# A change to a kernel

A Trainium2 kernel in raw Bass. Each change is traced through the code before it is run; then its result is given, and at the end why.

## The kernel

This version passes the check below. Parts that the changes do not touch are left out, as marked.

~~~python
from contextlib import ExitStack
import numpy as np
import concourse.bass as bass
from concourse import mybir
ALU = mybir.AluOpType
ACT = mybir.ActivationFunctionType
F32 = mybir.dt.float32
F32R = mybir.dt.float32r
P = 128
NB = 2
SEQ = 4096
D = 256
DI = 512
H = 8
HD = DI // H
NS = 128
# ... lines 17 to 19 left out
KI = DI // P
MC = CONV // P
# ... lines 22 to 27 left out
GROUP = 256
CH = GROUP // P
STEPS = SEQ // GROUP
MGROUP = 512
MT = MGROUP // P
MSTEPS = SEQ // MGROUP
# ... lines 34 to 40 stand in the diff
ROWS = NE * CAP + NE * P
TILES = NB * SEQ // P
BLOCKS = NB * SEQ * TOPK // P + NE
PAIRS = BLOCKS // 2
# ... lines 45 to 49 left out
def build(nc, t, x2_dram, h_dram, h2_dram, par_dram, cs_dram, xs_dram, ys_dram, out):
    ctx = ExitStack()
    def sb(name, shape, dt=F32):
        return ctx.enter_context(nc.sbuf_tensor(name, shape, dt))
# ... lines 54 to 62 left out
    with ctx:
        bank = [ctx.enter_context(nc.psum_tensor(f"bank{n}", [P, 512], F32)) for n in range(8)]
        mod = [sb(f"mod{b}", [P, 4, KD]) for b in range(NB)]
        gate_b_row = [sb(f"gb_row{b}", [P, D]) for b in range(NB)]
        ident = sb("ident", [P, P])
        minus_half = sb("minus_half", [P, MT])
        gate_ln = sb("gate_ln", [P, NB, 2, D])
# ... lines 70 to 79 left out
        mixer(nc, sem, taken, clear_semaphores, tables, t, mod, gate_b_row, gate_ln, ident, minus_half, bank, run, h_dram, h2_dram, par_dram,
# ... lines 81 to 83 left out
        with sparse:
            blocks(nc, sem, ident, bank, wh, wl, rows_at, weights_at, xs_dram, ys_dram, x2, x2_dram)
        combine(nc, sem, gate_b_row, ident, bank, sh, sl, x2, h2_dram, x2_dram, ys_dram, out)
def split3(pe, out, a_hi, a_lo, b_hi, b_lo, start, stop):
    pe.matmul(out, a_hi, b_hi, start=start, stop=False, skip_group_check=True)
    pe.matmul(out, a_hi, b_lo, start=False, stop=False, skip_group_check=True)
# ... lines 90 to 96 stand in the diff
    GROUPS = NB * MSTEPS
    CHUNKS = SEQ // P
    ALL = CHUNKS * H
    ROWS_DT = MSTEPS * H
# ... lines 101 to 104 left out
    with ExitStack() as ctx:
        def sb(name, shape, dt=F32):
            return ctx.enter_context(nc.sbuf_tensor(name, shape, dt))
# ... lines 108 to 113 left out
        pos = sb("pos", [P, 2, D])
        mag = sb("mag", [P, 2, D])
        lnw = sb("lnw", [P, 2, D])
# ... lines 117 to 125 stand in the diff
        head = sb("head", [EROWS, H, P])
        x = [sb(f"px{n}", [P, MT, D]) for n in range(XBUF)]
        st = two("pst", [P, MT, 6])
        mv = two("pmv", [P, MT, 2])
        rs = two("prs", [P, MT])
        shift = two("pshift", [P, MT - BY_DVE])
        hT = [sb(f"phT{n}", [P, KD, MGROUP]) for n in range(HBUF)]
        dt_rows = two("dt_rows", [ROWS_DT, MGROUP])
        v, size, u, s, s2, acc, dt, a = (two(f"dt_{n}", [P, ALL]) for n in range(8))
        pars = two("pars", [P, STEPS, PARS, CH * H])
        whole, coarse, fine = v, acc, size
        sums = two("sums", [P, PIECES, ALL // P, P], F32R)
        DT_ROWS = bank[4], bank[5]
        DT = bank[6], bank[0]
        SUM0 = bank[6][:, ALL:2 * ALL], bank[1][:, 0:ALL]
        SUM12 = bank[7], bank[2]
        TURNED = (bank[4], bank[7]), (bank[3], bank[4])
        MOD_COLS = bank[5]
        MOD_ROWS = bank[6:8]
# ... lines 145 to 181 left out
        pieces = [(t["W_in"][:, k, :], win[0][:, k, :], win[1][:, k, :]) for k in range(KD)]
        pieces.append((t["W_out"], wout[0][:, :, :].rearrange("p a b -> p (a b)"),
                       wout[1][:, :, :].rearrange("p a b -> p (a b)")))
# ... lines 185 to 191 stand in the diff
        def rows(dram, n):
            b, j = divmod(n, MSTEPS)
            return dram[b, j * (MT // CH):(j + 1) * (MT // CH)]
        def store_piece(eng, b, p, done):
            ends = cs_dram[b].rearrange("s c h p i -> (s c h) p i")[:, p, :]
            eng.wait_ge(piece_done, PIECES * b + p + 1)
            eng.dma_start(ends.rearrange("(g r) i -> r g i", r=P), sums[b][:, p, :, :].bitcast(F32)).then_inc(done, 16)
        with nc.Block() as block:
            @block.sync
            def _(sp):
# ... lines 202 to 206 left out
                def store(n):
                    sp.wait_ge(hT_done, KD * (n + 1))
                    sp.dma_start(rows(h_dram[0], n).rearrange("s p k t -> p k s t"),
                                 hT[n % HBUF][:, :, :].rearrange("p k (s t) -> p k s t", t=GROUP)
# ... lines 211 to 215 left out
                def first_loads():
# ... lines 217 to 220 left out
                    sp.wait_ge(first_out, 16 * (1 + PIECES))
# ... lines 222 to 234 left out
                sp.dma_start(ident[:, :], t["ident"]).then_inc(ident_in, 16)
                sp.dma_start(lnw[:, :, :], t["ln_wb"]).then_inc(lnw_in, 16)
                for dst, name in consts:
                    sp.dma_start(dst[tuple(slice(None) for _ in dst.shape)], t[name]).then_inc(c_in, 16)
                sp.dma_start(head[:, :, :], t["minus_head"]).then_inc(head_in, 16)
                for n in range(2, XBUF):
                    load(n)
                for n, (src, _, _) in enumerate(pieces):
                    sp.dma_start(raw[n][:, :], src).then_inc(w_in[n], 16)
# ... lines 244 to 256 left out
                sp.wait_ge(c_in, CONSTS + 16 * (1 + 1 + PIECES))
# ... lines 258 to 260 left out
            def _(pe):
                def turn(n):
                    pe.wait_ge(xn_done, n + 1)
                    pe.wait_ge(xn2_done, n + 1)
                    for k in range(KD):
                        if n >= 2:
                            pe.wait_ge(hT_done, KD * (n - 2) + k + 1)
                        for c in range(MT):
                            last = pe.transpose(bank[n % 2 * KD + k][:, c * P:(c + 1) * P],
                                                x[n % XBUF][:, c, k * P:(k + 1) * P], ident[:, :])
                        last.then_inc(xnT_ps, 1)
                def project_dt(n):
                    b, j = divmod(n, MSTEPS)
                    place = slice((MSTEPS - 1 - j) * H, (MSTEPS - 1 - j) * H + ROWS_DT)
                    pe.wait_ge(hT_done, KD * (n + 1))
                    for k in range(KD):
                        last = pe.matmul(DT_ROWS[b][0:ROWS_DT, :], w_dt[:, k, place], hT[n % HBUF][:, k, :],
                                         start=(j == 0 and k == 0), stop=(j == MSTEPS - 1 and k == KD - 1),
                                         skip_group_check=True)
                    last.then_inc(dt_ps, 1)
                def turn_dt(b):
                    pe.wait_ge(taken_rows, b + 1)
                    by_chunk = DT[b][:, 0:ALL].rearrange("p (j c h) -> p j c h", c=MT, h=H)
                    for c in range(MT):
                        last = pe.transpose(by_chunk[:, :, c, :], dt_rows[b][:, c * P:(c + 1) * P],
                                            ident[0:ROWS_DT, 0:ROWS_DT])
                    last.then_inc(dt_turned, 1)
                def sum_up(b):
# ... lines 289 to 295 stand in the diff
                    pe.wait_ge(parts_done, 2 * b + n + 1)
                    if n == 1:
                        pe.wait_ge(ex_done, b + 1)
                    for g in range(ALL // P):
                        last = pe.matmul(TURNED[b][n][:, g * P:(g + 1) * P], part[:, g * P:(g + 1) * P], upto[:, :],
# ... lines 301 to 347 left out
            def _(act):
# ... lines 349 to 364 left out
                def weights_hi(n):
# ... lines 366 to 368 left out
                    act.activation(pieces[n][1], raw[n][:, :], ACT.Copy).then_inc(hi_done, 1)
                def take_rows(b):
                    act.wait_ge(dt_ps, (b + 1) * MSTEPS)
                    act.activation(dt_rows[b][:, :], DT_ROWS[b][0:ROWS_DT, :], ACT.Copy).then_inc(taken_rows, 1)
# ... lines 373 to 375 left out
                def exp_sums(b):
                    act.wait_ge(sums_ps, 2 * b + 2)
                    act.activation(pars[b][:, :, 2, :], SUM12[b][:, 0:ALL].rearrange("p (s c) -> p s c", c=CH * H), ACT.Exp
                                   ).then_inc(pars_done, 1)
                    act.activation(s2[b][:, :], SUM12[b][:, ALL:2 * ALL], ACT.Exp).then_inc(ex_done, 1)
# ... lines 381 to 383 left out
                def pieces_hi(b):
                    for n in range(2):
                        act.wait_ge(turned_ps, 2 * b + n + 1)
                        act.activation(sums[b][:, 2 * n, :, :].rearrange("p g i -> p (g i)"), TURNED[b][n][:, 0:ALL], ACT.Copy
                                       ).then_inc(piece_done, 1)
                        act.wait_ge(piece_done, PIECES * b + 2 * n + 2)
# ... lines 390 to 392 left out
                act.activation(c_wide[:, :, :, :], c_silu[:, :, :].unsqueeze(3).to_broadcast([P, KD, NB, P]),
                               ACT.Copy).then_inc(wide_done, 1)
                normalize(0)
                act.wait_ge(mod_done, 1)
                for n in range(GROUPS):
                    if n + 1 < GROUPS:
                        normalize(n + 1)
# ... lines 400 to 407 stand in the diff
                            act.activation(ends_j[c][PIECES * H:EROWS, :], ones[PIECES * H:EROWS, :], ACT.Copy)
                            last = act.activation(ends_i[c][:, :, :], head[:, :, :], ACT.Copy)
                        last.then_inc(heads_set, 1)
                    if 4 <= n < 4 + len(pieces):
                        weights_hi(n - 4)
                    if n == 8:
# ... lines 414 to 425 left out
                for p in range(2, PIECES):
                    store_piece(act, 1, p, c_in)
            @block.vector
            def _(dve):
# ... lines 430 to 474 left out
                def steps(tile):
                    return tile[:, :].rearrange("p (s c) -> p s c", c=CH * H)
                def argument(b):
                    dve.wait_ge(dt_turned, b + 1)
                    then_wait(dve.tensor_tensor(heads(v[b]), DT[b][:, 0:ALL].rearrange("p (c h) -> p c h", h=H), each(dtb),
# ... lines 480 to 493 left out
                def step_sizes(b):
# ... lines 495 to 499 left out
                    dve.tensor_copy(pars[b][:, :, 0, :], steps(dt[b])).then_inc(pars_done, 1)
# ... lines 501 to 508 left out
                def pieces_lo(b):
                    for n in range(2):
                        dve.wait_ge(piece_done, PIECES * b + 2 * n + 1)
# ... lines 512 to 515 left out
                    dve.tensor_tensor(pars[b][:, :, 3, :], steps(dt[b]), steps(s2[b]), ALU.mult).then_inc(pars_done, 1)
# ... lines 517 to 535 left out
                dve.memset(minus_half[:, :], -0.5).then_inc(half_done, 1)
# ... lines 537 to 573 left out
            def _(pool):
                pool.memset(w_dt[:, :, 0:ROWS_DT - H], 0.0)
                pool.memset(w_dt[:, :, ROWS_DT:], 0.0).then_inc(zeroed, 1)
                pool.wait_ge(half_done, 1)
                for n in range(GROUPS):
                    pool.wait_ge(eps_done, n + 1)
                    pool.tensor_tensor(rs[n % 2][:, :], rs[n % 2][:, :], minus_half[:, :], ALU.pow
                                       ).then_inc(root_done, 1)
                    if n == 2:
                        for b in range(NB):
                            pool.memset(state[b][:, :], 0.0)
                            pool.memset(xc[b][:, :, GROUP:GROUP + TAPS - 1], 0.0)
# ... lines 586 to 590 left out
def mixer(nc, sem, taken, clear_semaphores, tables, t, mod, gate_b_row, gate_ln, ident, minus_half, bank, run, h_dram, h2_dram, par_dram,
          cs_dram, x2_dram, xs_dram):
    with ExitStack() as ctx:
        inner = ctx.enter_context(ExitStack())
        def sb(name, shape, dt=F32):
            return inner.enter_context(nc.sbuf_tensor(name, shape, dt))
        def both(name, shape, dt=F32):
            return [sb(f"{name}{b}", shape, dt) for b in range(NB)]
        def kept(name, shape, dt=F32):
            return ctx.enter_context(nc.sbuf_tensor(name, shape, dt, side="right"))
# ... lines 601 to 603 left out
        def sems(name, per_step=None):
            pair = [sem(f"{name}{b}") for b in range(NB)]
            if per_step:
                counts.extend((s, per_step) for s in pair)
            return pair
# ... lines 609 to 616 stand in the diff
        glub = sb("glub", [P, 2 * KD])
        ones = kept("ones", [P, P])
        earlier = kept("earlier", [P, P])
# ... lines 620 to 635 left out
        tap_done = sems("tap_done", MC * (TAPS - 1))
        xs_done = sems("xs_done", 3)
        xT_ps = sems("xT_ps", CH)
# ... lines 639 to 644 stand in the diff
        xend_done = sems("xend_done", CH)
        yin_ps = sems("yin_ps", CH)
        yst_ps = sems("yst_ps", CH)
# ... lines 648 to 666 left out
        ag_done = sems("ag_done", 1)
        y2_done = sems("y2_done", 1)
        y2T_ps = sems("y2T_ps", 1)
        ln2 = sems("ln2", 3)
        early_counts, counts = counts, []
        kept_semaphores = len(taken)
        ends_j = [sb(f"ends_j{c}", [EROWS, P], F32R) for c in range(CH)]
        par = both("par", [P, PARS, CH, H])
        hT = [[sb(f"hT_{b}{p}", [P, KD, GROUP]) for p in range(2)] for b in range(NB)]
        ends_i = [sb(f"ends_i{c}", [EROWS, H, P], F32R) for c in range(CH)]
# ... lines 677 to 683 stand in the diff
                       ([tiles[1] for tiles in hT], hT_in, par[0], par_in[0], ends_j, [pair[0] for pair in ends_in]),
                       h_dram, par_dram, cs_dram, xs_dram)
        clear_semaphores(kept_semaphores)
# ... lines 687 to 690 left out
        hTh = both("hTh", [P, KD, GROUP], F32R)
        hTl = both("hTl", [P, KD, GROUP], F32R)
        zs = both("zs", [P, CH, DI])
        cv = both("cv", [P, MC, GROUP])
        xdt = both("xdt", [P, CH, DI])
        xend = both("xend", [P, CH, DI])
        bg = both("bg", [P, 2, CH, NS])
        dec = both("dec", [P, CH, H, P])
# ... lines 699 to 701 left out
        yTh = sb("yTh", [P, KI, GROUP], F32R)
        yTl = sb("yTl", [P, KI, GROUP], F32R)
        y1 = both("y1", [P, KD, GROUP])
        y1h = sb("y1h", [P, KD, GROUP], F32R)
        y1l = sb("y1l", [P, KD, GROUP], F32R)
        sg = both_kept("sg", [P, KD, GROUP])
        nmr = both_kept("nmr", [P, CH])
        h2 = [[kept(f"h2_{b}{p}", [P, KD, GROUP]) for p in range(2)] for b in range(NB)]
# ... lines 710 to 769 left out
        hi_done, lo_done, consts, run_done, count_ps, pad_done, cols_done, rows_ready, link, padding0, padding1 = (
            sem("p_" + n) for n in ("hi_done", "lo_done", "consts", "run_done", "count_ps", "pad_done", "cols_done",
# ... lines 772 to 774 left out
        def Q(b, n):
            return bank[4 * b + n]
# ... lines 777 to 810 left out
        def positions(pe, g, p):
# ... lines 812 to 825 left out
            pe.matmul(POS[:, 0:MT * NE].rearrange("p (c e) -> p c e", e=NE), ones[:, :],
                      run[:, :].unsqueeze(1).to_broadcast([P, MT, NE]),
                      start=False, stop=True, skip_group_check=True).then_inc(pos_ps, 1)
# ... lines 829 to 844 left out
        def score_tanh(act, b, g, p):
# ... lines 846 to 848 left out
            act.activation(score[p][:, CH * b:CH * (b + 1), :].rearrange("p c e -> p (c e)"),
                           Q(1 - b, 0)[:, 0:CH * NE], ACT.Tanh, scale=0.5).then_inc(tanh2_done[b], 1)
# ... lines 851 to 957 left out
        with nc.Block() as block:
            @block.sync
            def _(sp):
# ... lines 961 to 1018 left out
                for tile, name in ((first, "block_first"), (pad0, "pad0")):
                    sp.dma_start(tile[:, :], t[name]).then_inc(consts, 16)
                sp.dma_start(pad_ids[:, :, :], t["pads"][0:NE * P, D:RW].rearrange("(e p) r -> p e r", p=P)
                             ).then_inc(consts, 16)
# ... lines 1023 to 1050 left out
            def _(pe):
                def project_xbc(b, i, pair):
# ... lines 1053 to 1062 left out
                    for m in range(2):
                        col = DI + (2 * pair + m) * P
                        for k in range(KD):
                            last = split3(pe, Q(b, pair)[:, m * GROUP:(m + 1) * GROUP],
                                          win[0][:, k, col:col + P], win[1][:, k, col:col + P],
                                          hTh[b][:, k, :], hTl[b][:, k, :], k == 0, k == KD - 1)
                    last.then_inc(xbc_ps[b], 1)
                def project_z(b, i, c):
                    tok = slice(c * P, (c + 1) * P)
                    pe.wait_ge(xc_done[b], 3 * i + c + 1)
                    pe.wait_ge(tap0_done[b], 3 * i + c + 1)
                    for k in range(KD):
                        last = split3(pe, Q(b, c)[:, :], hTh[b][:, k, tok], hTl[b][:, k, tok],
                                      win[0][:, k, 0:DI], win[1][:, k, 0:DI], k == 0, k == KD - 1)
                    last.then_inc(z_ps[b], 1)
                def x_by_token(b, i, c):
                    pe.wait_ge(xs_done[b], 3 * i + 2)
                    pe.wait_ge(zs_done[b], CH * i + c + 1)
                    for m in range(KI):
                        last = pe.transpose(Q(b, c)[:, m * P:(m + 1) * P], cv[b][:, m, c * P:(c + 1) * P],
                                            ident[:, :])
                    last.then_inc(xT_ps[b], 1)
                def b_by_token(b, i):
                    pe.wait_ge(xs_done[b], 3 * i + 3)
                    pe.wait_ge(dec_done[b], CH * i + CH)
                    for c in range(CH):
                        tok = slice(c * P, (c + 1) * P)
# ... lines 1090 to 1096 stand in the diff
                    pe.wait_ge(ends_in[c][b], 32 * (i + 1))
                    if c == 0:
                        pe.wait_ge(xc_done[b], 3 * i + 3)
# ... lines 1100 to 1102 left out
                            pe.wait_ge(rows_done[b], i - 2)
                        if b == 1 and above_zero(i - 1):
                            pe.wait_ge(pos_read, i - 1)
# ... lines 1106 to 1119 stand in the diff
                    pe.wait_ge(xend_done[b], CH * i + c + 1)
                    for m in range(KI):
                        pe.matmul(Q(b, c)[:, m * P:(m + 1) * P], cv[b][:, m, c * P:(c + 1) * P], skip_w[:, m, :],
                                  start=(m == 0), stop=False, skip_group_check=True)
                    pe.wait_ge(w_done[b], CH * i + c + 1)
                    for h in range(H):
                        last = pe.matmul(Q(b, c)[:, h * HD:(h + 1) * HD], dec[b][:, c, h, :],
                                         xdt[b][:, c, h * HD:(h + 1) * HD], start=False, stop=True,
                                         skip_group_check=True)
                    last.then_inc(yin_ps[b], 1)
                def from_state(b, i, c):
                    pe.wait_ge(st_done[b], CH * i + c)
                    if c == 0:
                        pe.wait_ge(btok_done[b], i + 1)
                    else:
                        pe.wait_ge(y1s_done[b], CH * i + c)
                    pe.matmul(Q(b, 2)[:, :], cv[b][:, KI + 1, c * P:(c + 1) * P], state[b][:, :],
                              start=True, stop=True).then_inc(yst_ps[b], 1)
# ... lines 1138 to 1144 stand in the diff
                    pe.wait_ge(yn_done[b], CH * i + c + 1)
                    pe.wait_ge(y2s_done[b], CH * i + c + 1)
                    for m in range(KI):
                        last = pe.transpose(Q(b, c)[:, m * P:(m + 1) * P], yy[b][:, c, m * P:(m + 1) * P],
                                            ident[:, :])
                    last.then_inc(yT_ps[b], 1)
                def project_out(b, i):
# ... lines 1152 to 1154 left out
                    for m in range(KD):
                        for k in range(KI):
                            last = split3(pe, Q(b, 2)[:, m * GROUP:(m + 1) * GROUP],
                                          wout[0][:, k, m * P:(m + 1) * P], wout[1][:, k, m * P:(m + 1) * P],
                                          yTh[:, k, :], yTl[:, k, :], k == 0, k == KI - 1)
                    last.then_inc(o_ps[b], 1)
                def glu(b, i):
# ... lines 1162 to 1165 left out
                    for m in range(2 * KD):
                        for k in range(KD):
                            last = split3(pe, Q(b, 1 if m < KD else 2)[:, m % KD * GROUP:(m % KD + 1) * GROUP],
                                          wglu[0][:, k, m * P:(m + 1) * P], wglu[1][:, k, m * P:(m + 1) * P],
                                          y1h[:, k, :], y1l[:, k, :], k == 0, k == KD - 1)
                    last.then_inc(glu_ps[b], 1)
                def transpose_y2(b, i):
                    pe.wait_ge(y2_done[b], i + 1)
                    pe.wait_ge(tanh_done[b], i + 1)
                    for c in range(CH):
                        for k in range(KD):
                            last = pe.transpose(Q(b, 1)[:, c * D + k * P:c * D + (k + 1) * P],
# ... lines 1178 to 1238 left out
                pe.matmul(bank[4][:, 0:NE], ones[:, :], run[:, :], start=True, stop=True).then_inc(count_ps, 1)
# ... lines 1240 to 1247 left out
            def _(act):
                def split_h(b, i):
                    act.wait_ge(hT_in[b], 16 * (i + 1))
                    act.wait_ge(z_ps[b], CH * i)
                    act.activation(hTh[b][:, :, :], hT[b][i % 2][:, :, :], ACT.Copy).then_inc(hTh_done[b], 1)
                def silu_z(b, i, c):
                    act.wait_ge(z_ps[b], CH * i + c + 1)
                    act.wait_ge(y4_done[b], CH * i)
                    act.activation(zs[b][:, c, :], Q(b, c)[:, :], ACT.Silu).then_inc(zs_done[b], 1)
                def start_conv(b, i, pair):
# ... lines 1258 to 1261 left out
                    for m in range(2):
                        n = 2 * pair + m
                        last = act.activation(cv[b][:, n, :], Q(b, pair)[:, m * GROUP:(m + 1) * GROUP], ACT.Identity,
                                              bias=convb[:, n:n + 1], scale=convw[:, n, TAPS - 1:TAPS])
                    last.then_inc(tap0_done[b], 1)
                def copy_xbc(b, i, pair):
                    if pair == 0:
                        act.wait_ge(tap_done[b], MC * (TAPS - 1) * i)
                        act.activation(xc[b][:, :, 0:TAPS - 1], xc[b][:, :, GROUP:GROUP + TAPS - 1],
                                       ACT.Copy).then_inc(halo_done[b], 1)
                        act.wait_ge(halo_done[b], i + 1)
                    act.wait_ge(xbc_ps[b], 3 * i + pair + 1)
                    act.activation(xc[b][:, 2 * pair:2 * pair + 2, TAPS - 1:],
                                   Q(b, pair)[:, :].rearrange("p (m t) -> p m t", m=2),
                                   ACT.Copy).then_inc(xc_done[b], 1)
                def silu_xbc(b, i, pair):
                    act.wait_ge(tap_done[b], (MC * i + 2 * (pair + 1)) * (TAPS - 1))
                    v = cv[b][:, 2 * pair:2 * pair + 2, :]
                    act.activation(v, v, ACT.Silu).then_inc(xs_done[b], 1)
# ... lines 1281 to 1288 stand in the diff
                    act.wait_ge(yin_ps[b], CH * i)
                    for half_heads in range(2):
                        last = act.activation(
                            dec[b][:, c, 4 * half_heads:4 * half_heads + 4, :].rearrange("p h i -> p (h i)"),
                            Q(b, 2 + half_heads)[:, :], ACT.Exp)
                    last.then_inc(dec_done[b], 1)
# ... lines 1295 to 1299 left out
                def norm_y(b, i, c):
                    act.wait_ge(rr_done[b], CH * i + c + 1)
                    act.activation(yy[b][:, c, :], yy[b][:, c, :], ACT.Copy,
                                   scale=rr[b][:, c:c + 1]).then_inc(yn_done[b], 1)
                def split_yT(b, i, c):
                    act.wait_ge(yT_ps[b], CH * i + c + 1)
                    act.wait_ge(o_ps[1 - b], i + b)
                    act.activation(yTh[:, :, c * P:(c + 1) * P],
                                   Q(b, c)[:, :].rearrange("p (k t) -> p k t", k=KI),
                                   ACT.Copy).then_inc(yTh_done[b], 1)
                def split_y1(b, i):
                    act.wait_ge(y1_done[b], i + 1)
                    act.wait_ge(glu_ps[1 - b], i + b)
                    act.activation(y1h[:, :, :], y1[b][:, :, :], ACT.Copy).then_inc(y1h_done[b], 1)
                def halve_and_tanh(b, i):
# ... lines 1315 to 1317 left out
                    for m in range(KD):
                        act.activation(half_a[b][:, m, :], Q(b, 1)[:, m * GROUP:(m + 1) * GROUP], ACT.Identity,
# ... lines 1320 to 1377 left out
                def high(r):
                    act.wait_ge(raw_in[r % 2], 16 * (r // 2 + 1))
                    act.activation(wh[:, r, :] if r < NE else sh[:, :], raw[r % RAW], ACT.Copy).then_inc(hi_done, 1)
# ... lines 1381 to 1394 left out
            def _(dve):
                def conv(b, i, pair):
# ... lines 1397 to 1401 left out
                    for tap in range(TAPS - 1):
                        for m in (2 * pair, 2 * pair + 1):
                            if tap > 0:
                                dve.wait_ge(tap_done[b], n + (pair * (TAPS - 1) + tap - 1) * 2 + m % 2 + 1)
                            dve.scalar_tensor_tensor(cv[b][:, m, :], xc[b][:, m, tap:tap + GROUP],
                                                     convw[:, m, tap:tap + 1], cv[b][:, m, :],
                                                     ALU.mult, ALU.add).then_inc(tap_done[b], 1)
                def times_dt(b, i, c):
# ... lines 1410 to 1412 left out
                    dve.tensor_tensor(xdt[b][:, c, :].rearrange("p (h e) -> p h e", h=H),
                                      Q(b, c)[:, :].rearrange("p (h e) -> p h e", h=H),
                                      par[b][:, 0, c, :].unsqueeze(2).to_broadcast([P, H, HD]),
                                      ALU.mult).then_inc(xdt_done[b], 1)
                def times_end(b, i, c):
# ... lines 1418 to 1420 left out
                    dve.tensor_tensor(xend[b][:, c, :].rearrange("p (h e) -> p h e", h=H),
                                      Q(b, c)[:, :].rearrange("p (h e) -> p h e", h=H),
                                      par[b][:, 3, c, :].unsqueeze(2).to_broadcast([P, H, HD]),
# ... lines 1424 to 1433 stand in the diff
                    dve.tensor_tensor(yy[b][:, c, :].rearrange("p (h e) -> p h e", h=H),
                                      Q(b, 2)[:, :].rearrange("p (h e) -> p h e", h=H),
                                      par[b][:, 2, c, :].unsqueeze(2).to_broadcast([P, H, HD]),
                                      ALU.mult).then_inc(y1s_done[b], 1)
                def add_within(b, i, c):
                    dve.wait_ge(y1s_done[b], CH * i + c + 1)
                    dve.wait_ge(yin_ps[b], CH * i + c + 1)
                    dve.tensor_tensor(yy[b][:, c, :], yy[b][:, c, :], Q(b, c)[:, :],
                                      ALU.add).then_inc(y2s_done[b], 1)
                def new_state(b, i, c):
                    dve.wait_ge(add_ps[b], CH * i + c + 1)
                    dve.wait_ge(sdec_done[b], CH * i + c + 1)
                    dve.tensor_tensor(state[b][:, :], state[b][:, :], Q(b, 3)[:, :], ALU.add).then_inc(st_done[b], 1)
# ... lines 1447 to 1450 left out
                def split_yT(b, i, c):
                    dve.wait_ge(yTh_done[b], CH * i + c + 1)
                    tok = slice(c * P, (c + 1) * P)
                    dve.tensor_tensor(yTl[:, :, tok], Q(b, c)[:, :].rearrange("p (k t) -> p k t", k=KI),
                                      yTh[:, :, tok].bitcast(F32), ALU.subtract).then_inc(yTl_done[b], 1)
                def add_h(b, i):
# ... lines 1457 to 1459 left out
                    dve.tensor_tensor(y1[b][:, :, :], Q(b, 2)[:, :].rearrange("p (k t) -> p k t", k=KD),
# ... lines 1461 to 1508 left out
                def half(first, second, tail, soon=None, routed=None, chosen=None, placed=None, copied=None, sent=None, late=None, picked=None, located=None):
# ... lines 1510 to 1525 left out
                        assign(dve, *located)
                    if placed:
# ... lines 1528 to 1533 stand in the diff
                        times_decay(*second, 0)
                        scale_from_state(*second, 0)
# ... lines 1536 to 1574 left out
                dve.wait_ge(consts, 16 * 3)
# ... lines 1576 to 1586 left out
                for n, step in enumerate((1, 2, 4, 8)):
                    src, dst = sums[n % 2], sums[(n + 1) % 2]
                    dve.tensor_copy(dst[:, 0:step], src[:, 0:step])
                    then_wait(dve.tensor_tensor(dst[:, step:NE], src[:, step:NE], src[:, 0:NE - step], ALU.add))
                ends = sums[0][:, :].unsqueeze(1).to_broadcast([P, 3, NE])
                then_wait(dve.tensor_tensor(under[:, :, :], ends, first[:, :].unsqueeze(2).to_broadcast([P, 3, NE]),
# ... lines 1593 to 1698 left out
def blocks(nc, sem, ident, bank, wh, wl, rows_at, weights_at, xs_dram, ys_dram, x2, x2_dram):
# ... lines 1700 to 1703 left out
    with ExitStack() as ctx:
        def several(n, name, shape, dt=F32):
            return [ctx.enter_context(nc.sbuf_tensor(f"{name}{b}", shape, dt)) for b in range(n)]
# ... lines 1707 to 1728 left out
        with nc.Block() as block:
            @block.sync
            def _(sp):
# ... lines 1732 to 1740 left out
                for u in range(PAIRS):
                    if u % 10 == 5 and u // 10 < KEPT:
                        keep_x2(u // 10)
                    later = row_of(u + 1) if u + 1 < PAIRS else None
# ... lines 1745 to 1909 left out
def combine(nc, sem, gate_b_row, ident, bank, sh, sl, kept, h2_dram, x2_dram, ys_dram, out):
# ... lines 1911 to 1914 left out
    with ExitStack() as ctx:
        def several(n, name, shape, dt=F32):
            return [ctx.enter_context(nc.sbuf_tensor(f"{name}{b}", shape, dt)) for b in range(n)]
# ... lines 1918 to 1938 left out
        with nc.Block() as block:
# ... lines 1940 to 1980 left out
            def _(pe):
# ... lines 1982 to 1991 left out
                def add_up(g):
                    pe.wait_ge(fh_done, g + 1)
                    pe.wait_ge(fl_done, g + 1)
                    for n in (2 * g, 2 * g + 1):
                        if n >= 4:
                            pe.wait_ge(gated, n - 3)
                        for c in range(2):
                            tok = slice((n % 2 * 2 + c) * P, (n % 2 * 2 + c + 1) * P)
# ... lines 2000 to 2002 left out
                        for m in range(2):
                            last = pe.matmul(TOTAL[n % 4][:, :].rearrange("p (c d) -> p c d", c=2), ident[:, :],
                                             pair[n % 2][:, :, m, :], start=False, stop=(m == 1),
                                             skip_group_check=True)
# ... lines 2007 to 2013 left out
            def _(act):
                def split_h(g):
# ... lines 2016 to 2018 left out
                    act.activation(hh[g % 2][:, :, :], hT[g % HBUF][:, :, :], ACT.Copy).then_inc(hh_done, 1)
# ... lines 2020 to 2024 left out
                def split_f(g):
# ... lines 2026 to 2028 left out
                    act.activation(fh[g % 2][:, :], ff[g % 2][:, :], ACT.Copy).then_inc(fh_done, 1)
# ... lines 2030 to 2097 left out
def host_layout(inputs):
    a = {k.replace("L0_attn_", "").replace("L0_ffn_", "").replace("L0_", ""): np.asarray(v) for k, v in inputs.items()}
    pads = np.zeros((2 * NE * P, RW), np.float32)
    pads[:, D] = NB * SEQ * TOPK + np.arange(2 * NE * P)
# ... lines 2102 to 2104 left out
        return v.reshape(-1, P).T
    def everywhere(v, *shape):
        return np.broadcast_to(v, (P, *shape))
    def expert(w13, w2):
        return np.concatenate([slices(w13.T).reshape(P, KD * 2 * INTER), w2.T], axis=1)
    r = np.arange(P)
    out = {
        "x": a["x"].reshape(NB, STEPS, CH, P, D).transpose(0, 1, 3, 2, 4),
        "c_col": a["c"].T.reshape(KD, P, NB).transpose(1, 0, 2),
        "wmod": slices(a["wmod"]),
        "ln_wb": everywhere(np.stack([a["ln_w"], a["ln_b"]]), 2, D),
        "W_in": slices(a["W_in"]),
        "W_dt": slices(a["W_in"][:, -H:]),
        "W_out": slices(a["W_out"]).reshape(P, KI * D),
        "glu_w": slices(a["glu_w"]).reshape(P, KD * 2 * D),
        "rms_w": columns(a["rms_w"]),
        "conv_w": a["conv_w"].reshape(MC, P, TAPS).transpose(1, 0, 2),
# ... lines 2122 to 2124 left out
        "D_col": columns(np.repeat(a["D_skip"], HD)),
# ... lines 2126 to 2128 left out
        "experts": np.stack([expert(a["w13"][e], a["w2"][e]) for e in range(NE)] + [expert(a["w13_s"], a["w2_s"])]),
        "ident": np.eye(P, dtype=np.float32),
# ... lines 2131 to 2137 stand in the diff
        "slot0": everywhere(np.arange(NE, dtype=np.float32) * CAP + 1, MT, NE),
        "block_first": (np.arange(3)[None, :] * P + r[:, None]).astype(np.float32) * P,
        "tail_of": np.stack([((np.arange(MT)[None, :, None] // CH * SEQ + np.arange(MT)[None, :, None] % CH * P
                               - GROUP + r[:, None, None]) * TOPK + np.arange(TOPK)[None, None, :]).astype(np.float32),
                             np.zeros((P, MT, TOPK), np.float32)], axis=3),
        "pads": pads,
        "pad0": (np.arange(NE)[None, :] * CAP + r[:, None]).astype(np.float32),
    }
    return {k: np.ascontiguousarray(v) for k, v in out.items()}
def kernel(**inputs):
# ... lines 2148 to 2151 left out
    for name, a in host_layout(inputs).items():
        arrays[f"in_{name}"] = a
        t[name] = nc.dram_tensor(f"in_{name}", a.shape, mybir.dt.from_np(a.dtype), kind="ExternalInput").ap()
    x2_dram = nc.dram_tensor("x2_dram", (NB, STEPS, P, CH, D), F32, kind="Internal").ap()
    h_dram = [nc.dram_tensor(f"h_{n}", (NB, STEPS, P, KD, GROUP), F32, kind="Internal").ap() for n in ("t",)]
    par_dram = nc.dram_tensor("par_dram", (P, NB, STEPS, PARS, CH, H), F32, kind="Internal").ap()
    cs_dram = nc.dram_tensor("cs_dram", (NB, STEPS, CH, H, PIECES, P), F32, kind="Internal").ap()
    out = nc.dram_tensor("out", (NB, SEQ, D), F32, kind="ExternalOutput").ap()
    h2_dram = nc.dram_tensor("h2_dram", (NB, STEPS, P, KD, GROUP), F32, kind="Internal").ap()
# ... lines 2161 to 2165 left out
~~~

## The check

Each version is built for the chip and then run in the instruction-level simulator with its race detector on. The run must end, and the outputs must be finite and agree with the reference within bounds. A version can fail by a data race, a semaphore race, a deadlock, NaN or inf, wrong values, a read of memory that it has not written, or a refusal by the build. The simulator fills memory that was never written with NaN and refuses most reads of bytes that still belong to an earlier tile. The race detector takes semaphore waits and drains, with what follows from them, as order. Queue order serves between TensorE's matmuls and transposes, except in the row-tile case below; on another engine it does not order a compute instruction's write after an earlier compute instruction's read, whatever the distance. It also counts as data races, when nothing orders them, two engines on one PSUM bank and 32-partition quadrant, reads included; two matmuls from different row tiles of one tiling mode into one bank and quadrant; and two Pool instructions in which different Q7 cores both read or both write the same 16 partitions, the cores being counted from each operand's start partition. A wait on an engine's compute instruction covers its earlier compute instructions. Most reads of SBUF or PSUM bytes last written under another tensor's name are refused, padding included.

## Change 1, to the kernel above

~~~diff
--- before.py
+++ after.py
@@ -34,7 +34,6 @@
 PARS = 4
 PIECES = 4
 EROWS = PIECES * (H + 1)
-FAR = -2.0 ** 100
 SERIES = [1.0 / (2 * n + 1) for n in range(8, -1, -1)]
 EW = KD * 2 * INTER + D
 CAP = SEQ * NB + P
@@ -90,7 +89,7 @@
     return pe.matmul(out, a_lo, b_hi, start=False, stop=stop, skip_group_check=True)
 def stand_alone(eng, counter):
     eng.sem_inc(counter, 1)
-def prepare_tokens(nc, sem, t, mod, gate_b_row, gate_ln, ident, minus_half, bank, win, wout, wglu, after, far, convw,
+def prepare_tokens(nc, sem, t, mod, gate_b_row, gate_ln, ident, minus_half, bank, win, wout, wglu, upto, convw,
                    convb, skip_w, glub, route_consts, counts, ends_i, state, xc, best, run, first_tiles, h_dram,
                    par_dram, cs_dram, xs_dram):
     h_first, h_first_in, par_first, par_first_in, ends_j, ends_first_in = first_tiles
@@ -117,9 +116,7 @@
         raw = [sb(f"raw_w{n}", [P, cols]) for n, cols in enumerate((IN_COLS, IN_COLS, KI * D, KD * 2 * D))]
         rms = sb("rms", [P, KI])
         dcol = sb("dcol", [P, KI])
-        upto = sb("upto", [P, P])
-        after_raw = sb("after_raw", [P, P])
-        far_raw = sb("far_raw", [P, P])
+        after = sb("after", [P, P])
         dtb = sb("dtb", [P, H])
         negA = sb("negA", [P, H])
         w_dt = sb("w_dt", [P, KD, 2 * ROWS_DT - H])
@@ -185,7 +182,7 @@
         pieces.append((t["glu_w"], wglu[0][:, :, :].rearrange("p a b -> p (a b)"),
                        wglu[1][:, :, :].rearrange("p a b -> p (a b)")))
         OUT_PIECE = KD
-        consts = [(w_dt[:, :, ROWS_DT - H:ROWS_DT], "W_dt"), (rms, "rms_w"), (upto, "upto"), (after_raw, "after"), (far_raw, "far"), (convw, "conv_w"),
+        consts = [(w_dt[:, :, ROWS_DT - H:ROWS_DT], "W_dt"), (rms, "rms_w"), (upto, "upto"), (after, "after"), (convw, "conv_w"),
                   (convb, "conv_b"), (dtb, "dt_bias"), (negA, "A_log"), (dcol, "D_col"), (glub, "glu_b")] + route_consts
         CONSTS = 16 * len(consts)
         ones = route_consts[0][0]
@@ -289,7 +286,7 @@
                     pe.wait_ge(a_done, b + 1)
                     pe.matmul(SUM0[b], ones[:, :], a[b][:, :], start=True, stop=True).then_inc(sums_ps, 1)
                     pe.matmul(SUM12[b][:, 0:ALL], upto[:, :], a[b][:, :], start=True, stop=True)
-                    pe.matmul(SUM12[b][:, ALL:2 * ALL], after_raw[:, :], a[b][:, :], start=True, stop=True
+                    pe.matmul(SUM12[b][:, ALL:2 * ALL], after[:, :], a[b][:, :], start=True, stop=True
                               ).then_inc(sums_ps, 1)
                 def turn_sums(b, n):
                     part = (coarse, fine)[n][b]
@@ -400,8 +397,6 @@
                     modulate(n)
                     if n == 2:
                         act.wait_ge(c_in, CONSTS)
-                        for src, dst in ((after_raw, after), (far_raw, far)):
-                            act.activation(dst[:, :], src[:, :], ACT.Copy)
                     if n == 3:
                         act.wait_ge(head_in, 16)
                         for c in range(CH):
@@ -609,8 +604,7 @@
         win = [sb(f"win_{h}", [P, KD, IN_COLS], F32R) for h in ("hi", "lo")]
         wout = [sb(f"wout_{h}", [P, KI, D], F32R) for h in ("hi", "lo")]
         wglu = [sb(f"wglu_{h}", [P, KD, 2 * D], F32R) for h in ("hi", "lo")]
-        after = sb("after", [P, P], F32R)
-        far = sb("far", [P, P], F32R)
+        upto = sb("upto", [P, P])
         convw = sb("convw", [P, MC, TAPS])
         convb = sb("convb", [P, MC])
         skip_w = sb("skip_w", [P, KI, P])
@@ -639,6 +633,7 @@
         btg_ps = sems("btg_ps", 1)
         xdt_done = sems("xdt_done", CH)
         btok_done = sems("btok_done", 1)
+        kept_g = sems("kept_g", 1)
         dec_ps = sems("dec_ps", CH)
         dec_done = sems("dec_done", CH)
         w_done = sems("w_done", CH)
@@ -677,7 +672,7 @@
         state = both("state", [P, DI])
         xc = both("xc", [P, MC, TAPS - 1 + GROUP])
         best = kept("best", [P, MT, 8])
-        prepare_tokens(nc, sem, t, mod, gate_b_row, gate_ln, ident, minus_half, bank, win, wout, wglu, after, far,
+        prepare_tokens(nc, sem, t, mod, gate_b_row, gate_ln, ident, minus_half, bank, win, wout, wglu, upto,
                        convw, convb, skip_w, glub,
                        [(ones, "ones"), (earlier, "earlier"), (gatew, "gate_w"), (gateb, "gate_b"), (slot0, "slot0"),
                         (tail_of, "tail_of")], early_counts, ends_i, state, xc, best, run,
@@ -1090,7 +1085,7 @@
                         pe.transpose(Q(b, 2)[:, tok], cv[b][:, KI, tok], ident[:, :])
                     for c in range(CH):
                         tok = slice(c * P, (c + 1) * P)
-                        last = pe.matmul(Q(b, 2)[:, GROUP + c * P:GROUP + (c + 1) * P], cv[b][:, KI, tok],
+                        last = pe.matmul(Q(b, 3)[:, tok], cv[b][:, KI, tok],
                                          cv[b][:, KI + 1, tok], start=True, stop=True)
                     last.then_inc(btg_ps[b], 1)
                 def exponents(b, i, c):
@@ -1106,14 +1101,10 @@
                     else:
                         pe.wait_ge(dec_done[b], CH * i + c)
                     for half_heads in range(2):
-                        pe.matmul(Q(b, 2 + half_heads)[:, :].rearrange("p (h i) -> p h i", h=4), far[:, :],
-                                  after[:, :].unsqueeze(1).to_broadcast([P, 4, P]), start=True, stop=False,
-                                  skip_group_check=True)
-                    for half_heads in range(2):
                         heads = slice(half_heads * 4, half_heads * 4 + 4)
                         last = pe.matmul(Q(b, 2 + half_heads)[:, :], ends_j[c][:, :],
                                          ends_i[c][:, heads, :].rearrange("p h i -> p (h i)"),
-                                         start=False, stop=True, skip_group_check=True)
+                                         start=True, stop=True)
                     last.then_inc(dec_ps[b], 1)
                 def within(b, i, c):
                     pe.wait_ge(xdt_done[b], CH * i + c + 1)
@@ -1138,7 +1129,7 @@
                 def state_add(b, i, c):
                     pe.wait_ge(xend_done[b], CH * i + c + 1)
                     pe.wait_ge(btok_done[b], i + 1)
-                    pe.wait_ge(dec_done[b], CH * i + CH)
+                    pe.wait_ge(kept_g[b], i + 1)
                     pe.matmul(Q(b, 3)[:, :], bg[b][:, 0, c, :], xend[b][:, c, :],
                               start=True, stop=True).then_inc(add_ps[b], 1)
                 def transpose_y(b, i, c):
@@ -1281,8 +1272,7 @@
                 def copy_b(b, i):
                     act.wait_ge(btg_ps[b], i + 1)
                     act.wait_ge(add_ps[b], CH * i)
-                    act.wait_ge(w_done[b], CH * i)
-                    act.activation(bg[b][:, :, :, :].rearrange("p m c n -> p (m c n)"), Q(b, 2)[:, :],
+                    act.activation(bg[b][:, 0, :, :].rearrange("p c n -> p (c n)"), Q(b, 2)[:, 0:GROUP],
                                    ACT.Copy).then_inc(btok_done[b], 1)
                 def decays(b, i, c):
                     act.wait_ge(dec_ps[b], CH * i + c + 1)
@@ -1424,10 +1414,16 @@
                                       ALU.mult).then_inc(xend_done[b], 1)
                 def times_decay(b, i, c):
                     dve.wait_ge(dec_done[b], CH * i + c + 1)
-                    dve.wait_ge(btok_done[b], i + 1)
-                    dve.tensor_tensor(dec[b][:, c, :, :], dec[b][:, c, :, :],
-                                      bg[b][:, 1, c, :].unsqueeze(1).to_broadcast([P, H, P]),
-                                      ALU.mult).then_inc(w_done[b], 1)
+                    dve.wait_ge(kept_g[b], i + 1)
+                    dve.scalar_tensor_tensor(dec[b][:, c, :, :], dec[b][:, c, :, :], 1.0,
+                                             bg[b][:, 1, c, :].unsqueeze(1).to_broadcast([P, H, P]),
+                                             ALU.min, ALU.mult).then_inc(w_done[b], 1)
+                def keep_earlier(b, i):
+                    dve.wait_ge(btg_ps[b], i + 1)
+                    dve.wait_ge(w_done[b], CH * i)
+                    dve.tensor_tensor(bg[b][:, 1, :, :], Q(b, 3)[:, 0:GROUP].rearrange("p (c n) -> p c n", c=CH),
+                                      upto[:, :].unsqueeze(1).to_broadcast([P, CH, P]),
+                                      ALU.mult).then_inc(kept_g[b], 1)
                 def scale_from_state(b, i, c):
                     dve.wait_ge(yst_ps[b], CH * i + c + 1)
                     dve.wait_ge(yT_ps[b], CH * i)
@@ -1528,6 +1524,8 @@
                         assign(dve, *placed)
                     if tail:
                         gated(*tail)
+                    if second:
+                        keep_earlier(*second)
                     if tail:
                         norm2(*tail)
                     if second:
@@ -2131,7 +2129,6 @@
         "upto": (r[:, None] <= r[None, :]).astype(np.float32),
         "after": (r[:, None] > r[None, :]).astype(np.float32),
         "ones": np.ones((P, P), np.float32),
-        "far": np.eye(P, dtype=np.float32) * np.float32(FAR),
         "minus_head": np.broadcast_to(-(np.arange(EROWS)[:, None] // PIECES == np.arange(H)[None, :]
                                         ).astype(np.float32)[:, :, None], (EROWS, H, P)),
         "earlier": (r[:, None] < r[None, :]).astype(np.float32),
~~~

### Trace

1. Hunks in order.
- `FAR` goes.
- `prepare_tokens` takes `upto` in place of `after, far`. Its local tiles become one F32 `after`, and `consts` loses `far_raw`.
- `sum_up` reads `after`. The two ACT copies at `n == 2` go.
- The mixer allocates `upto` F32 [128,128] in place of two F32R tiles.
- Semaphore pair `kept_g` is added, count 1 per step.
- `b_by_token` puts the B·C products in Q(b,3) columns 0..255 instead of Q(b,2) columns 256..511.
- `exponents` loses the far/after matmuls and uses start=True, stop=True.
- `state_add` waits `kept_g` instead of `dec_done`.
- `copy_b` copies only `bg[:,0]` and loses its `w_done` wait.
- `times_decay` waits `kept_g` instead of `btok_done` and becomes min with 1.0, then multiply.
- `keep_earlier` is new on DVE and is called between `gated` and `norm2`.
- The host loses `far`.

2. Constants. Is any count stale? `CONSTS = 16 * len(consts)` follows the list, one entry shorter; later waits such as `CONSTS + 16 * (1 + 1 + PIECES)` are relative to it. Both `after` and `upto` are filled by the same `consts` loop of DMAs, each under its own name. The host still emits "upto" and "after". The wait of PE for them lies in omitted lines or follows through `a_done`; it served `upto` and `after_raw` alike, and the removed ACT copies incremented nothing. `act.wait_ge(c_in, CONSTS)` at n == 2 remains.

3. Lifetime of `upto`. It sits in the mixer's `inner` stack beside `win`, and `prepare_tokens` runs while that stack is open. It is written by DMA in the first Block and read by DVE in the later one. PE waits on the chain that needs `upto` before SUM12, so the load is complete long before. In the printed lines nobody else writes it. Space: the mixer loses 1024 bytes and gains 512 per partition; the preparation loses 1536 and gains 512. Nothing grows.

4. Exponents. Each half is one matmul: `ends_j[c]` [36,128] against 512 columns into one bank. Does start=True suit? It is now the only matmul of its group, so it overwrites all 512 columns. Both operands are F32R as before, at start partition 0, so row tiles do not vary. The TensorE rule of one bank per output holds.

5. Mask orientation. The product has lhsT = B (`cv[:, KI]`) and rhs = C (`cv[:, KI+1]`), so partitions are j and columns i. `dec` has partition j from `ends_j`. The old mask sent j > i to exp(-2^100) = 0. `upto` is 1 where j <= i, the exact complement, and `keep_earlier` zeroes the product for j > i. For j <= i the exponent is a sum of negative terms, so min with 1.0 changes at most a rounding excess. The values agree.

6. Exp without the mask. For j > i the exponent is positive, a sum over up to 127 steps. Can it exceed 88 and give inf? The printed lines do not bound `A_log` or dt, so it may. min(inf, 1.0) = 1.0, then times 0 = 0; the clamp comes before the multiply in `ALU.min, ALU.mult`, so no inf·0 arises. The exponent pieces are finite, so NaN has no source. An inf could stand in `dec` between `decays` and `times_decay`, the only reader before `within`, which waits `w_done`. The stated criterion asks for finite outputs; a stricter intermediate check stays a residual risk.

7. Q(b,3) over a step i. Exponents c = 0 and 1 write it; `decays` reads it, bringing `dec_done` to CH*i+CH. `b_by_token` waits `dec_done >= CH*i+CH`, then writes columns 0..255. `btg_ps` reaches i+1 after the last matmul. DVE `keep_earlier` waits `btg_ps >= i+1` and reads. `state_add` waits `kept_g >= i+1` before overwriting. So is an ACT read of the bank still open? No: `dec_done` precedes the write. At i = 1 the `dec_done` wait is 4, `btg_ps` 2, `kept_g` 2; at the last step, i = 16, 34, 17 and 17. The `new_state` read of the previous step must already be ordered before `exponents` writes the bank; those waits are partly omitted, but `b_by_token` follows through `dec_done`.

8. Q(b,2). `copy_b` reads columns 0..255 after `btg_ps`, and `from_state` at c = 0 waits `btok_done`. ACT on bank 2 and DVE on bank 3 are different banks, so no collision arises between them.

9. Removed waits. `state_add` lost `dec_done`: `kept_g` implies `btg_ps`, which implies it. `copy_b` lost `w_done`, which guarded `bg[:,1]`, no longer written there; `bg[:,0]` is read by `state_add` and guarded by `add_ps >= CH*i`. `times_decay` lost `btok_done`: it reads `bg[:,1]`, now from DVE itself, with an explicit `kept_g` wait, which the Trainium skill requires for a same-engine read-after-write. The write-after-read of `bg[:,1]` is covered by `w_done >= CH*i` (2, 4, ..., 32). The `dec` overwrite in `decays` is covered by `yin_ps`, which follows `w_done` through `within`.

10. Operand legality. `keep_earlier` has one PSUM input and one SBUF broadcast, shapes [128,2,128] on both sides, and an F32 SBUF output. The VectorE rule of at most one PSUM tensor input holds. `scalar_tensor_tensor` takes two SBUF inputs starting at partition 0, so no quadrant mismatch.

11. Order on DVE and deadlock. `keep_earlier(*second)` waits for a product that needs `xs_done`, `dec_done` and PE progress. It stands after `gated(tail)` and before `norm2(tail)`. Could PE block before `b_by_token(second)` on something from `norm2`? Could `state_add(second)` stand on PE before the tail's `glu`, which `gated` needs? The PE issue order is in omitted lines, so this cannot be fully traced. Among the printed bodies, `b_by_token` waits only `xs_done` and `dec_done`, and neither names a product of `norm2`; `within` already depends on `times_decay`, which comes later in the same half. No printed cycle appears.

12. Semaphores. In the mixer's Block `kept_g` has one incrementer, DVE, by 1, with waits i+1. It is listed in `counts` with 1 per step, matching one `keep_earlier` per step, and is made before `early_counts` is split off, like its neighbours. The total cannot be formed.

13. Weighing. No fault follows from the printed lines. The riskiest new access is the DVE read of Q(b,3), closed by `pe.wait_ge(kept_g[b], i + 1)` on one side and `btg_ps` on the other. Left over are an inf in `dec`, neutralised by `ALU.min`, and the unseen PE order. The forecast is that the version will pass.

Verdict before the run: it passes the check (chance of passing: 77 in 100).

### Result

The version produced NaN or inf.

~~~text
NonfiniteError: dt.float32@bank3_set:[[512, 128], [1, 512]]_acted has 6400 nonfinite elements, 9.765625%
~~~

## Why change 1 failed

Another version passed the same check. Against the failing version:

~~~diff
--- before.py
+++ after.py
@@ -34,6 +34,8 @@
 PARS = 4
 PIECES = 4
 EROWS = PIECES * (H + 1)
+STEPS_AT = [n for n in range(1, P) if n % 3 != 2 or n > 3 * (EROWS - 1)]
+FAR = -2.0 ** 100
 SERIES = [1.0 / (2 * n + 1) for n in range(8, -1, -1)]
 EW = KD * 2 * INTER + D
 CAP = SEQ * NB + P
@@ -117,10 +119,11 @@
         rms = sb("rms", [P, KI])
         dcol = sb("dcol", [P, KI])
         after = sb("after", [P, P])
+        later = sb("later", [P, P])
         dtb = sb("dtb", [P, H])
         negA = sb("negA", [P, H])
         w_dt = sb("w_dt", [P, KD, 2 * ROWS_DT - H])
-        head = sb("head", [EROWS, H, P])
+        head = sb("head", [P, H, P])
         x = [sb(f"px{n}", [P, MT, D]) for n in range(XBUF)]
         st = two("pst", [P, MT, 6])
         mv = two("pmv", [P, MT, 2])
@@ -182,7 +185,7 @@
         pieces.append((t["glu_w"], wglu[0][:, :, :].rearrange("p a b -> p (a b)"),
                        wglu[1][:, :, :].rearrange("p a b -> p (a b)")))
         OUT_PIECE = KD
-        consts = [(w_dt[:, :, ROWS_DT - H:ROWS_DT], "W_dt"), (rms, "rms_w"), (upto, "upto"), (after, "after"), (convw, "conv_w"),
+        consts = [(w_dt[:, :, ROWS_DT - H:ROWS_DT], "W_dt"), (rms, "rms_w"), (upto, "upto"), (after, "after"), (later, "later"), (convw, "conv_w"),
                   (convb, "conv_b"), (dtb, "dt_bias"), (negA, "A_log"), (dcol, "D_col"), (glub, "glu_b")] + route_consts
         CONSTS = 16 * len(consts)
         ones = route_consts[0][0]
@@ -400,7 +403,8 @@
                     if n == 3:
                         act.wait_ge(head_in, 16)
                         for c in range(CH):
-                            act.activation(ends_j[c][PIECES * H:EROWS, :], ones[PIECES * H:EROWS, :], ACT.Copy)
+                            for rows_of in (slice(PIECES * H, 2 * PIECES * H), slice(2 * PIECES * H, P)):
+                                act.activation(ends_j[c][rows_of, :], later[rows_of, :], ACT.Copy)
                             last = act.activation(ends_i[c][:, :, :], head[:, :, :], ACT.Copy)
                         last.then_inc(heads_set, 1)
                     if 4 <= n < 4 + len(pieces):
@@ -665,10 +669,10 @@
         ln2 = sems("ln2", 3)
         early_counts, counts = counts, []
         kept_semaphores = len(taken)
-        ends_j = [sb(f"ends_j{c}", [EROWS, P], F32R) for c in range(CH)]
+        ends_j = [sb(f"ends_j{c}", [P, P], F32R) for c in range(CH)]
         par = both("par", [P, PARS, CH, H])
         hT = [[sb(f"hT_{b}{p}", [P, KD, GROUP]) for p in range(2)] for b in range(NB)]
-        ends_i = [sb(f"ends_i{c}", [EROWS, H, P], F32R) for c in range(CH)]
+        ends_i = [sb(f"ends_i{c}", [P, H, P], F32R) for c in range(CH)]
         state = both("state", [P, DI])
         xc = both("xc", [P, MC, TAPS - 1 + GROUP])
         best = kept("best", [P, MT, 8])
@@ -2106,6 +2110,7 @@
     def expert(w13, w2):
         return np.concatenate([slices(w13.T).reshape(P, KD * 2 * INTER), w2.T], axis=1)
     r = np.arange(P)
+    steps = np.array(STEPS_AT)[:, None]
     out = {
         "x": a["x"].reshape(NB, STEPS, CH, P, D).transpose(0, 1, 3, 2, 4),
         "c_col": a["c"].T.reshape(KD, P, NB).transpose(1, 0, 2),
@@ -2129,8 +2134,12 @@
         "upto": (r[:, None] <= r[None, :]).astype(np.float32),
         "after": (r[:, None] > r[None, :]).astype(np.float32),
         "ones": np.ones((P, P), np.float32),
-        "minus_head": np.broadcast_to(-(np.arange(EROWS)[:, None] // PIECES == np.arange(H)[None, :]
-                                        ).astype(np.float32)[:, :, None], (EROWS, H, P)),
+        "later": np.concatenate([np.zeros((PIECES * H, P)), np.ones((PIECES, P)), r[None, :] >= steps]
+                                ).astype(np.float32),
+        "minus_head": np.concatenate([
+            np.broadcast_to(-(np.arange(EROWS)[:, None] // PIECES == np.arange(H)[None, :]).astype(np.float32)[:, :, None],
+                            (EROWS, H, P)),
+            np.broadcast_to(np.float32(FAR) * (r[None, :] < steps).astype(np.float32)[:, None, :], (P - EROWS, H, P))]),
         "earlier": (r[:, None] < r[None, :]).astype(np.float32),
         "slot0": everywhere(np.arange(NE, dtype=np.float32) * CAP + 1, MT, NE),
         "block_first": (np.arange(3)[None, :] * P + r[:, None]).astype(np.float32) * P,
~~~

The message names an activation result taken from `bank3`: 6400 of 65536 elements nonfinite. `decays` applies `ACT.Exp` to `Q(b, 2 + half_heads)`, so with b = 0 bank 3 carries heads 4 to 7. The change removed the `far`/`after` matmuls, which put -2^100 on every j > i before the Exp. Without them the exponent there is a positive sum over up to 127 steps. Above about 88 fp32 exp overflows, so the Exp itself returns inf, before `ALU.min` in `times_decay` can act.

The rule comes from the check, which fails a version for NaN or inf, and from the message, which names an activation result inside the kernel and not an output.

The repair enlarges `ends_j`/`ends_i` to 128 rows: 36 old and 92 from `STEPS_AT`. A row adds FAR where j >= s and i < s. The omitted steps are never adjacent, so every pair at least two apart is masked again. For a neighbouring pair at an omitted step the one-step positive exponent stays, left to `upto`. This cures the overflow rather than hiding it, provided one step stays below 88; the inputs are not printed.

On a chip harm is unlikely: `ALU.min` gives 1.0 and the `upto` zero gives 0. No chip run shows VectorE's min on inf.

The trace in hindsight. Step 6 went wrong. It found the positive exponent and wrote that "an inf could stand in `dec` between `decays` and `times_decay`", then set it aside because "the stated criterion asks for finite outputs", keeping a stricter intermediate check only as "a residual risk". The message shows that the run refuses a nonfinite activation result inside the kernel too, so the clamp, which runs on another engine after the Exp has written its result, could not close it. Step 13 repeated this with "neutralised by `ALU.min`".

The printed code gave the warning: the removed matmuls masked ahead of `ACT.Exp`, and a clamp to 1.0 is needed only if the Exp exceeds 1 there. The trace left the size of the exponent open ("it may") yet forecast a pass.

Step 5's agreement of values describes the masked product, and so does not bear on the Exp. Step 3's byte totals hold. The trace named no second fault.

To carry over. When a mask moves from before an Exp to after it, bound the unmasked exponent against fp32 overflow at the Exp itself. Where the check counts inf on the way, a later clamp or a multiply by zero does not close that.
